# A change to a kernel

A Trainium2 kernel in raw Bass for eight cores. Each change is traced through the code before it is run; then its result is given, and at the end why.

## The inputs

The reference program's inputs, by name, type and shape, before any split over the cores:

~~~text
L0_attn_h_t: float32 [4, 1024, 128]
L0_attn_W_DQ: float32 [128, 32]
L0_attn_b_DQ: float32 [32]
L0_attn_W_UQ: float32 [32, 1024]
L0_attn_b_UQ: float32 [1024]
L0_attn_W_DKV: float32 [128, 32]
L0_attn_b_DKV: float32 [32]
L0_attn_W_UK: float32 [32, 1024]
L0_attn_b_UK: float32 [1024]
L0_attn_W_UV: float32 [32, 1024]
L0_attn_b_UV: float32 [1024]
L0_attn_W_QR: float32 [32, 256]
L0_attn_b_QR: float32 [256]
L0_attn_W_KR: float32 [128, 32]
L0_attn_b_KR: float32 [32]
L0_attn_W_O: float32 [1024, 128]
L0_attn_b_O: float32 [128]
L0_ffn_wqkv: float32 [2, 128, 1536]
L0_ffn_q_scale: float32 [2, 64]
L0_ffn_k_scale: float32 [2, 64]
L0_ffn_wo: float32 [2, 512, 128]
L0_ffn_ln_g: float32 [2, 128]
L0_ffn_ln_b: float32 [2, 128]
L0_ffn_w1: float32 [2, 128, 682]
L0_ffn_b1: float32 [2, 682]
L0_ffn_w2: float32 [2, 341, 128]
L0_ffn_b2: float32 [2, 128]
L0_c: float32 [4, 128]
L0_wmod: float32 [128, 768]
~~~

## The kernel

This version passes the check below. Parts that the changes do not touch are left out, as marked.

~~~python
from contextlib import ExitStack
import numpy as np
import concourse.bass as bass
from concourse import mybir
ALU = mybir.AluOpType
ACT = mybir.ActivationFunctionType
AX = mybir.AxisListType
F32 = mybir.dt.float32
F16 = mybir.dt.float16
BF16 = mybir.dt.bfloat16
P = 128
B, S, D = 4, 1024, 128
NCORES = 8
T, NT = 116, 5
NQ = T * NT
# ... lines 16 to 21 left out
H, DK, DC, DR = 8, 128, 32, 32
LAT = DC + DR
QK_SCALE = float(DK + DR) ** -0.5
# ... lines 25 to 30 left out
QQ = NQ // 4
STACK = P // DC
NQB = 3
SPLIT = 3 * DC
DEPTH, LH, LD, WIN = 2, 8, 64, 64
HALO = DEPTH * (WIN + 2)
assert OWN + TR * NR == S and NQ == OWN + LEAD and 2 * OWN + LEAD >= S + HALO and TOKENS == OWN + WIN
INNER = LH * LD
PAIRS = LH // 2
LOC_SCALE = 8.0
HID = D * 4 * 2 // 3
FC = 3
FCW = [P, P, HID - 2 * P]
FPAD = FC * P
NORM_FLOOR2 = 1e-24
LN_SHIFT = 20
MASKED = -1e30
NV = 3
EXP_LN = "natural_log_exp_and_others"
def columns(**widths):
    at, n = {}, 0
    for name, width in widths.items():
        at[name] = (n, width)
        n += width
    return at, n
EARLY, EARLY_W = columns(ident=P, ct=1, wcols=2 * D, wdown=P + SPLIT, bkv=1, bq=1, bv=DC, flag=1)
MLA_QK, MLA_QK_W = columns(uq=(DC + 1) * H, uk=DC * H)
MLA_VO, MLA_VO_W = columns(uv=(DC + 1) * H, o=D * H)
FFN, FFN_W = columns(wqkv=3 * INNER, qs=LD, ks=LD, wo=PAIRS * D, w1=2 * FPAD, b1=2 * FC, lng=1, lnb=1, w2=FC * D)
def wait(eng, sem, n):
    if n > 0:
        eng.wait_ge(sem, n)
class Bank:
    def __init__(self, ctx, nc, g, name, width=BANK):
        self.data = ctx.enter_context(nc.psum_tensor(name, [P, width], F32))
        self.full, self.free = g.sem(f"{name}_full"), g.sem(f"{name}_free")
# ... lines 67 to 70 left out
    def wait_free(self, pe, key):
        wait(pe, self.free, self.turns[key][1])
    def wait_full(self, eng, key, part=0):
        eng.wait_ge(self.full, self.turns[key][0] + part)
    def wait_read(self, eng, key, but=0):
        eng.wait_ge(self.free, self.turns[key][2] - but)
# ... lines 77 to 79 left out
def latent_keys(nc, g):
    with ExitStack() as ctx:
        sb, sem = g.sba, g.sem
# ... lines 83 to 102 left out
        x_in = [sem("x_own_in"), sem("x_rest_in")]
        early_in, mla_in, rows_in = sem("early_in"), sem("mla_qk_in"), sem("rows_in")
        exp_c, den = sb("exp_c", [P, 1]), sb("den", [P, 2])
        exp_done, silu_step, mod_mm, mod_ev = sem("exp_c_done"), sem("silu_step"), sem("mod_mm"), sem("mod_ev")
        stat_done, var_ln, rstd_raw, rstd_step, xn_done = (sem(n) for n in ("stat_done", "var_ln", "rstd_raw", "rstd_step", "xn_done"))
        xT_mm, hT_done, k_mm, cq_mm = (sem(n) for n in ("xT_mm", "hT_done", "k_mm", "cq_mm"))
        cq_hi, wq_mm, wq_hi, eps_set = (sem(n) for n in ("cq_hi", "wq_mm", "wq_hi", "eps_set"))
        g.k_mm = k_mm
        ones_set, thrice = sem("ones_set"), sem("thrice")
# ... lines 112 to 129 left out
        def _(pool):
            fills = [(g.k2[LAT:P, :], 0.0), (g.k2[LAT:LAT + 1, :], 1.0), (g.q2[LAT:P, :, :], 0.0)]
            fills += [(part, 0.0) for part in (g.hT[LD:P, :, 0:1], g.gT[LD:P, :, 0:1], g.kT[:, :, :, 0:WIN], g.v_mix[0:WIN, 0, :])]
# ... lines 133 to 138 left out
            pool.tensor_scalar(g.edge[:, :], ident, ec("flag")[:, 0:1], None, ALU.mult).then_inc(g.filled, 1)
        @block.vector
        def _(dve):
# ... lines 142 to 153 left out
            def deviations(k):
# ... lines 155 to 159 left out
                dve.scalar_tensor_tensor(out=half, in0=raw, scalar=-0.5, in1=raw, op0=ALU.mult, op1=ALU.mult).then_inc(rstd_step, 1)
                dve.wait_ge(rstd_step, 3 * k + 1)
                dve.tensor_tensor(prod, half, var, ALU.mult).then_inc(rstd_step, 1)
                dve.wait_ge(rstd_step, 3 * k + 2)
                dve.scalar_tensor_tensor(out=rstd[:, cols], in0=prod, scalar=1.5, in1=raw, op0=ALU.add, op1=ALU.mult).then_inc(rstd_step, 1)
            def modulation():
# ... lines 166 to 170 left out
                dve.tensor_tensor(g.silu_c[:, :], ec("ct"), den[:, 1:2], ALU.mult).then_inc(silu_step, 1)
            def normalise(k):
                dve.wait_ge(rstd_step, 3 * k + 3)
                for i in GROUPS[k]:
                    dve.tensor_scalar(xn[rows(i), i, :], x(i), mv[rows(i), i, 0:1], rstd[rows(i), i:i + 1],
                                      ALU.subtract, ALU.mult).then_inc(xn_done, 1)
            def query_weights():
                for n, full in enumerate((bank_wq[2 * DC:SPLIT, 0:H * DC].rearrange("p (h c) -> p h c", h=H), wqr[2 * DC:SPLIT])):
                    dve.wait_ge(wq_hi, n + 1)
                    for c in (n * DC, LAT + n * DC):
                        low = g.wq[2 * DC:SPLIT, :, c:c + DC]
                        dve.scalar_tensor_tensor(out=low, in0=full, scalar=QK_SCALE, in1=low, op0=ALU.mult, op1=ALU.subtract).then_inc(g.wq_lo, 1)
# ... lines 183 to 188 left out
            def modulation_operand():
                dve.wait_ge(silu_step, 3)
                dve.tensor_scalar(g.silu_cb[:, :], g.ones[:, :], g.silu_c[:, 0:1], None, ALU.mult).then_inc(g.cb_done, 1)
# ... lines 192 to 202 left out
        def _(act):
            act.preload_act_table_set(EXP_LN)
            def modulation():
                act.wait_ge(early_in, 16)
                act.activation(exp_c[:, :], ec("ct"), ACT.Exp, scale=-1.0).then_inc(exp_done, 1)
            def deviations(k):
# ... lines 209 to 211 left out
                act.activation(lnv[:, cols], mv[:, cols, 1], ACT.Ln, bias=g.eps[:, 0:1]).then_inc(var_ln, 1)
                act.wait_ge(var_ln, k + 1)
                act.activation(newton[:, 1, cols], lnv[:, cols], ACT.Exp, scale=-0.5).then_inc(rstd_raw, 1)
            def modulation_columns():
                act.wait_ge(mod_mm, 1)
                act.activation(mod_cols[:, :], bank_wq[:, BANK - 2:BANK], ACT.Identity)
                act.activation(scale1[:, :], bank_wq[:, BANK - 1:BANK], ACT.Identity, bias=1.0).then_inc(mod_ev, 1)
            def modulate(n, cols, bank, turned):
                act.wait_ge(xT_mm, turned)
                act.wait_ge(mod_ev, 1)
                act.activation(hT[:, cols], bank[:, 0:cols.stop - cols.start], ACT.Identity, bias=mod_cols[:, 0:1],
                               scale=scale1[:, 0:1]).then_inc(hT_done, 1)
            def repeat_weights():
                act.wait_ge(mla_in, 16)
                act.activation(wuq3[:, :, :].rearrange("p h (n c) -> p h n c", c=DC), wuq[:, :, None, 0:DC].to_broadcast([P, H, SPLIT // DC, DC]),
                               ACT.Identity).then_inc(thrice, 1)
            def absorbed():
                act.wait_ge(wq_mm, 1)
                act.wait_ge(rows_in, 32)
                for n, full in enumerate((bank_wq[0:SPLIT, 0:H * DC].rearrange("p (h c) -> p h c", h=H), wqr)):
                    act.activation(both(n), full[:, :, None, :].to_broadcast([SPLIT, H, 2, DC]), ACT.Identity, scale=QK_SCALE).then_inc(wq_hi, 1)
                for c in (0, LAT):
                    act.activation(g.bq[c:c + DC, :], bank_wq[0:DC, H * DC:H * DC + H], ACT.Identity, scale=QK_SCALE)
                    bias = act.activation(g.bq[c + DC:c + LAT, :], bqr[c + DC:c + LAT, :], ACT.Identity, scale=QK_SCALE)
                bias.then_inc(g.bq_set, 1)
            def queries():
                for j in range(2):
                    act.wait_ge(cq_mm, j + 1)
                    act.activation(g.cq[:, QDOWN[j]], bank_cq[j][0:SPLIT, 0:QDOWN[j].stop - QDOWN[j].start], ACT.Identity,
                                   bias=ec("bq")[0:SPLIT, :]).then_inc(cq_hi, 1)
# ... lines 242 to 295 left out
HEAD_AT = dict(
# ... lines 297 to 308 left out
    divide=((30.53,), (33.92,), (45.11,), (52.53,), (69.64,), (83.77,), (100.97,), (108.09,)))
# ... lines 310 to 312 left out
OTHER_AT = dict(
# ... lines 314 to 329 left out
    bias=-18.20)
# ... lines 331 to 333 left out
def head_order():
    out = []
    put = lambda at, name, *which: out.append((at, len(out), name, which))
    for name, heads in HEAD_AT.items():
        for u, times in enumerate(heads):
            for i, at in enumerate(times):
                if name in ("query", "rows", "place", "invert", "divide"):
# ... lines 341 to 350 left out
def latent_heads(nc, g):
    with ExitStack() as ctx:
        sb, sem = g.sba, g.sem
# ... lines 354 to 359 left out
        bank_s, bank_o = (s0, s1), (o0, o1)
# ... lines 361 to 365 left out
        neg_max = sb("neg_max", [P, 2, NT], F16)
# ... lines 367 to 369 left out
        sums, inverse, o_stack = sb("sums", [P, 2, 2, NQ]), sb("inverse", [P, QQ]), sb("o_stack", [P, H // STACK, NQ])
        mc = lambda n, w: g.mla[:, MLA_VO[n][0]:MLA_VO[n][0] + MLA_VO[n][1]].rearrange("p (h w) -> p h w", w=w)
        wuv, wout = mc("uv", DC + 1), mc("o", D)
        bank_wov, bank_mod, bank_bias = bank_s[0][:, 0:H // STACK * D], bank_s[1], bank_s[0][:, BANK // 2:BANK // 2 + D]
        bank_last = (None, *bank_s)
        gain = sb("gain", [P, DEPTH, 2, LD])
        stats = sb("stats2", [P, LT, 6])
        lnv, raw, var, half, prod = (sb(n, [P, LT]) for n in ("lnv2", "raw2", "var2", "half2", "prod2"))
        centred = sem("centred")
        stat_done, var_ln, rstd_raw, rstd_step, val_mm, val_ev = (sem(n) for n in ("stat2", "var_ln2", "rstd_raw2", "rstd_step2", "val_mm", "val_ev"))
        q_hi, bias_done = sem("q_hi"), sem("bias_done")
        s_mm, exp_done, pv_mm, sum_mm, sum_step = (sem(n) for n in ("s_mm", "exp_done", "pv_mm", "sum_mm", "sum_step"))
        ident_set = sem("ident_set")
        inverted, divided, last_mm, last_add = (sem(n) for n in ("inverted", "divided", "last_mm", "last_add"))
        bias_gated, x_biased, wov_gated, gain_done = (sem(n) for n in ("bias_gated", "x_biased", "wov_gated", "gain_done"))
        mod_mm, wov_mm, bias_mm, mod_ev, wov_ev, gate_step, gated = (
            sem(n) for n in ("mod_rows_mm", "wov_mm", "bias_mm", "mod_rows_ev", "wov_ev", "gate_step", "gated"))
# ... lines 387 to 391 left out
        adds, added = 0, {}
        for u in range(H):
            for part in SUMS[u]:
                for t in part:
                    if len(part) > 1:
                        added[u * KT + t] = adds + max(t - part.start, 1)
# ... lines 398 to 411 left out
        def _(pe):
# ... lines 413 to 433 left out
            def max_rows(u):
# ... lines 435 to 441 left out
                for t in range(NT):
                    row = LAT + 32 * (t // 4)
                    mm = pe.matmul(pair.data[row:row + 1, (t % 4) * T:(t % 4 + 1) * T], neg_max[0:T, u % 2, t:t + 1], ident_h[0:T, 0:T],
                                   start=True, stop=True)
                mm.then_inc(pair.full, 1)
            def scores(u, c):
# ... lines 448 to 457 left out
                wait(pe, exp_done, n - NSB + 1)
                half, tile = CHUNKS[c]
                cols = QSPLIT[1 if tile is None else 0]
                for i, t in enumerate(range(half * REST, (half + 1) * REST) if tile is None else (tile,)):
                    out = bank_s[n % NSB][:, i * T:(i + 1) * T] if tile is None else bank_s[n % NSB][:, 0:4 * T]
# ... lines 463 to 465 left out
            def values(u, t):
                if t == 0:
                    wait(pe, divided, u + 1 - NOB)
# ... lines 469 to 474 left out
            def sum_weights(u, n):
                part = SUMS[u][n]
                if len(part) > 1:
                    pe.wait_ge(sum_step, added[u * KT + part[-1]])
                else:
                    pe.wait_ge(exp_done, u * NCH + chunk_of[part[0]] + 1)
                of = sums[:, u % 2, n, :] if len(part) > 1 else probs[:, part[0], :]
# ... lines 482 to 484 left out
                if n == len(SUMS[u]) - 1:
                    mm.then_inc(sum_mm, 1)
                    if u == H - 1:
                        keep_warm(pe, g, bank_s[0], 9)
# ... lines 489 to 520 left out
            def absorb_bias():
# ... lines 522 to 524 left out
                for h in range(H):
                    mm = pe.matmul(bank_bias, wuv[:, h, DC:DC + 1].to_broadcast([P, P]), wout[:, h, :], start=(h == 0), stop=(h == H - 1))
                mm.then_inc(bias_mm, 1)
            run(dict(score=scores, weigh=values, max=max_scores, query=queries, rows=max_rows, sum=sum_weights, output=output,
                     values=latent_values, rows0=lambda: modulation_rows((0, 1)), rows1=lambda: modulation_rows((2, 3)),
                     absorb0=lambda: absorb_values(range(0, H // 2)), absorb1=lambda: absorb_values(range(H // 2, H)),
                     bias=absorb_bias))
        @block.scalar
        def _(act):
            def high_keys(j):
                act.wait_ge(g.k_mm, j + 1)
                act.activation(g.k1[:, j * BANK:(j + 1) * BANK], g.bank_k[j][:, :], ACT.Identity, bias=bkv).then_inc(g.k_hi, 1)
            def upper_keys():
                act.wait_ge(g.k_mm, 2)
                act.activation(g.k3[LAT:P, :], g.bank_k[1][LAT:P, :], ACT.Identity, bias=bkv[LAT:P, :]).then_inc(g.k3_done, 1)
            def key_copies(j):
                act.wait_ge(g.k_mm, j + 1)
                act.activation(g.k2[0:LAT, j * BANK:(j + 1) * BANK], g.bank_k[j][0:LAT, :], ACT.Identity, bias=bkv[0:LAT, :]).then_inc(g.k2_done, 1)
            def query_hi(u, j):
# ... lines 544 to 547 left out
                act.activation(q1[:, u % NQB, QSPLIT[j]], pair.data[:, j * BANK:j * BANK + width(j)], ACT.Identity, bias=g.bq[:, u:u + 1]).then_inc(q_hi, 1)
            def exps(u, c):
# ... lines 550 to 553 left out
                if u >= 1:
                    before = (u - 1) * KT + tiles[-1]
                    act.wait_ge(pv_mm, max(WEIGH_TURN[u - 1, t] for t in tiles))
                    wait(act, sum_step, max(added.get(before - i, 0) for i in range(len(tiles) + 1)))
                    if any(len(part) == 1 and part[0] in tiles for part in SUMS[u - 1]):
                        act.wait_ge(sum_mm, u)
                if tile is None:
                    out, of = probs[:, tiles[0]:tiles[-1] + 1, QSPLIT[1]], bank_s[n % NSB][:, 0:4 * T].rearrange("p (t n) -> p t n", n=T)
                else:
                    out, of = probs[:, tile, QSPLIT[0]], bank_s[n % NSB][:, 0:4 * T]
# ... lines 564 to 580 left out
            def deviations(i):
                tiles = slice(PARTS[LAST][i].start, PARTS[LAST][i].stop)
                act.wait_ge(stat_done, 2 * tiles.stop)
                act.activation(lnv[:, tiles], g.mv2[:, tiles, 1], ACT.Ln, bias=g.eps[:, 0:1]).then_inc(var_ln, 1)
                act.wait_ge(var_ln, i + 1)
                act.activation(raw[:, tiles], lnv[:, tiles], ACT.Exp, scale=-0.5).then_inc(rstd_raw, 1)
# ... lines 587 to 589 left out
        def _(dve):
# ... lines 591 to 604 left out
            def maximum(u, t):
                pair = pair_of["max", u, t]
                pair.wait_full(dve, ("max", u, t))
                dve.tensor_reduce(neg_max[0:T, u % 2, t:t + 1], pair.data[0:T, :], AX.X, ALU.max, negate=True).then_inc(pair.free, 1)
            def invert(u):
                dve.wait_ge(sum_mm, u + 1)
                wait(dve, divided, u)
                dve.reciprocal(inverse[:, :], bank_o[u % NOB][:, sum_part]).then_inc(inverted, 1)
            def divide(u):
                dve.wait_ge(inverted, u + 1)
                head = slice(u % STACK * DC, (u % STACK + 1) * DC)
                for j in range(4):
                    rows = slice(DC * j, DC * (j + 1))
                    div = dve.tensor_tensor(o_stack[head, u // STACK, j * QQ:(j + 1) * QQ], bank_o[u % NOB][rows, o_part], inverse[rows, :], ALU.mult)
# ... lines 619 to 632 left out
            def rows_of(i):
# ... lines 634 to 647 left out
                for t in part:
                    dve.scalar_tensor_tensor(out=g.r[:, t, :], in0=g.x[:, t, :], scalar=g.mv2[:, t, 0:1], in1=g.mod[:, 2, :],
                                             op0=ALU.subtract, op1=ALU.mult).then_inc(centred, 1)
                dve.wait_ge(rstd_raw, i + 1)
                dve.scalar_tensor_tensor(out=half[:, tiles], in0=raw[:, tiles], scalar=-0.5, in1=raw[:, tiles], op0=ALU.mult, op1=ALU.mult).then_inc(rstd_step, 1)
                dve.wait_ge(rstd_step, 3 * i + 1)
                dve.tensor_tensor(prod[:, tiles], half[:, tiles], var[:, tiles], ALU.mult).then_inc(rstd_step, 1)
                dve.wait_ge(rstd_step, 3 * i + 2)
                dve.scalar_tensor_tensor(out=g.rstd2[:, tiles], in0=prod[:, tiles], scalar=1.5, in1=raw[:, tiles], op0=ALU.add, op1=ALU.mult).then_inc(rstd_step, 1)
                dve.wait_ge(rstd_step, 3 * i + 3)
                for t in part:
                    dve.wait_ge(centred, t + 1)
                    dve.scalar_tensor_tensor(out=g.r[:, t, :], in0=g.r[:, t, :], scalar=g.rstd2[:, t:t + 1], in1=g.mod[:, 1, :],
                                             op0=ALU.mult, op1=ALU.add).then_inc(g.rows_ready, 1)
            def latent_values():
                dve.wait_ge(val_mm, 1)
                dve.tensor_tensor(g.val[:, :, 0:DC], bank_o[0][:, 0:KT * DC].rearrange("p (t c) -> p t c", c=DC),
                                  bv[:, None, :].to_broadcast([P, KT, DC]), ALU.add).then_inc(val_ev, 1)
            def bias():
# ... lines 667 to 669 left out
            run(dict(low0=lambda: low_keys(0), low1=lambda: low_keys(1), query_lo=query_lo, reduce=maximum, bias_add=bias, values_out=latent_values,
                     invert=invert, divide=divide, add=lambda stack, i: add_output(stack, i) if stack < LAST else None))
# ... lines 672 to 674 left out
        def _(pool):
            def gate(n):
# ... lines 677 to 679 left out
                pool.tensor_scalar(sgn[:, :], row, 0.0, 2.0, ALU.is_ge, ALU.mult).then_inc(gate_step, 1)
# ... lines 681 to 683 left out
                pool.tensor_tensor(mag[:, :], sgn[:, :], row, ALU.mult).then_inc(gate_step, 1)
# ... lines 685 to 687 left out
                pool.tensor_tensor(row, sgn[:, :], mag[:, :], ALU.mult).then_inc(gate_step, 1)
# ... lines 689 to 694 left out
            def gate_output():
# ... lines 696 to 698 left out
                pool.tensor_tensor(g.wov[:, :, :], g.wov[:, :, :], g.mod[:, 0:1, :].to_broadcast([P, H // STACK, D]), ALU.mult).then_inc(wov_gated, 1)
                pool.tensor_tensor(bias_g[:, :], out_bias[:, :], g.mod[:, 0, :], ALU.mult).then_inc(bias_gated, 1)
                pool.wait_ge(bias_gated, 1)
                pool.tensor_tensor(g.x[:, :, :], g.x[:, :, :], bias_g[:, None, :].to_broadcast([P, LT, D]), ALU.add).then_inc(x_biased, 1)
            def gains():
                pool.wait_ge(g.ffn_in, 16 * (DEPTH + 3))
                for l in range(DEPTH):
                    for i, n in enumerate(("qs", "ks")):
                        pool.tensor_scalar(gain[:, l, i, :], g.ffn_col(l, n), (LOC_SCALE, 1.0)[i], None, ALU.mult).then_inc(gain_done, 1)
                pool.wait_ge(gain_done, 2 * DEPTH)
            def rotary_cos(l, i):
                pool.tensor_tensor(g.rope_l[:, l, :, i, :], g.rope[:, :, i, :], gain[:, l, i:i + 1, :].to_broadcast([P, LT, LD]), ALU.mult)
            def rotary_sin(l, i):
                half = LD // 2
                for j in range(2):
                    to, of = slice(j * half, (j + 1) * half), slice((1 - j) * half, (2 - j) * half)
                    pool.tensor_tensor(g.rope_l[:, l, :, 2 + i, to], g.rope[:, :, 2 + i, to],
                                       gain[:, l, i:i + 1, of].to_broadcast([P, LT, half]), ALU.mult).then_inc(g.prepared, 1)
            def gate_down():
                w2 = g.ffn_col(DEPTH - 1, "w2").rearrange("p (c d) -> p c d", d=D)
                pool.tensor_tensor(w2, w2, g.mod[:, 3:4, :].to_broadcast([P, FC, D]), ALU.mult).then_inc(g.prepared, 1)
# ... lines 720 to 728 left out
            for u in range(H):
                if u >= 2:
                    pool.wait_ge(sum_mm, u - 1)
                for n, part in enumerate(SUMS[u]):
                    for t in part[1:]:
                        pool.wait_ge(exp_done, u * NCH + chunk_of[t] + 1)
                        wait(pool, sum_step, steps)
                        before = probs[:, t - 1, :] if t == part[1] else sums[:, u % 2, n, :]
                        pool.tensor_tensor(sums[:, u % 2, n, :], before, probs[:, t, :], ALU.add).then_inc(sum_step, 1)
# ... lines 738 to 740 left out
TILE_AT = dict(
    q=(0.83, 7.47, 12.79, 20.34, 26.50, 51.53, 73.32, 78.55, 93.09, 100.09),
    k=(-0.11, 9.43, 12.65, 24.55, 31.84, 55.65, 75.98, 82.56, 93.95, 103.54),
    v=(6.65, 10.56, 14.37, 26.23, 38.50, 58.54, 77.85, 86.12, 97.77, 102.48),
    q_out=(1.70, 6.64, 15.99, 24.71, 29.43, 54.00, 73.79, 80.20, 97.60, 101.07),
    k_out=(3.57, 8.23, 14.58, 25.40, 32.62, 54.05, 74.57, 83.40, 98.89, 109.53),
    v_out=(4.92, 11.83, 19.66, 27.85, 40.99, 64.71, 78.52, 89.32, 99.24, 110.14),
    rot_q=(2.46, 8.77, 15.68, 23.45, 32.99, 53.97, 75.96, 82.43, 97.18, 101.29),
    rot_k=(4.18, 10.70, 17.75, 24.93, 37.31, 55.78, 77.56, 84.83, 98.70, 109.76),
    sin_q=(-13.04, 15.96, 26.02, 35.77, 41.60, 55.13, 75.32, 84.14, 96.98, 103.81),
    sin_k=(4.53, 10.54, 12.36, 32.77, 46.42, 57.67, 78.20, 85.41, 97.85, 107.96),
    add_q=(7.01, 18.15, 27.70, 38.17, 44.78, 57.36, 79.67, 84.88, 98.23, 107.16),
    add_k=(9.62, 16.84, 25.69, 36.54, 48.57, 58.58, 79.86, 91.29, 101.34, 110.37),
# ... lines 754 to 760 stand in the diff
    qT_out=(11.03, 27.09, 30.74, 40.88, 52.38, 66.33, 85.86, 91.10, 111.92, 114.40),
    kT_out=(13.95, 20.11, 30.79, 45.17, 53.43, 65.87, 84.33, 93.48, 108.15, 115.84),
    score=(13.66, 26.22, 32.63, 46.43, 57.21, 65.24, 88.13, 95.72, 111.90, 116.56),
    weigh=(26.65, 35.97, 44.43, 59.05, 70.52, 80.31, 102.75, 108.74, 121.99, 125.78),
    o_out=(32.64, 37.63, 48.21, 62.06, 71.03, 81.39, 108.23, 113.31, 124.21, 130.89),
    proj=(34.44, 40.77, 48.29, 64.87, 71.54, 82.32, 111.10, 112.08, 125.56, 127.53),
    x_out=(34.76, 44.25, 49.47, 69.25, 72.92, 84.60, 113.08, 113.38, 124.54, 129.41),
# ... lines 768 to 773 stand in the diff
    turn=((21.03, 25.72), (30.80, 34.01), (40.34, 42.26), (54.41, 57.42), (60.17, 65.74), (72.43, 76.06), (96.02, 100.07), (103.04, 103.58), (118.76, 119.83), (122.48, 125.13)),
    turn_out=((22.97, 24.02), (33.54, 34.72), (41.58, 45.12), (54.01, 59.33), (62.72, 67.40), (72.97, 78.59), (97.55, 99.83), (103.98, 106.68), (119.32, 121.47), (123.32, 124.47)))
GROUP_AT = dict(
    turn_x=(38.07, 50.71, 75.04, 93.17, 112.40, 128.53),
    turn_x_out=(36.85, 52.64, 74.18, 94.42, 115.69, 133.40),
    turn_x_shift=(36.13, 51.44, 73.87, 94.93, 113.58, 130.76),
    mean=(39.36, 52.32, 76.93, 95.51, 116.33, 128.92),
    cen=(38.98, 55.68, 76.78, 95.33, 116.20, 131.66),
    cen2=(38.39, 55.03, 75.73, 98.78, 119.65, 134.01),
    var=(39.87, 57.60, 77.61, 96.75, 118.89, 132.07),
    rstd=(40.40, 55.80, 78.21, 99.18, 120.83, 135.60),
    hn=(43.32, 60.63, 80.08, 99.85, 122.04, 132.18),
    down=(49.73, 71.31, 90.63, 111.04, 133.25, 140.91),
# ... lines 787 to 798 left out
SHIFT_AT = dict(
    shift=(7.60, 9.90),
    shift_add=(7.90, 11.80))
HIDDEN_GROUPS = [[(0,), (1, 2), (3, 4)], [(0,), (1, 2), (3, 4)]]
class Tile:
    def __init__(self, n):
        self.n, self.l, self.t, self.two = n, n // LT, n % LT, n % 2
# ... lines 806 to 846 left out
        for i, at in enumerate(times):
            put(at, name, i + 1)
    return [(name, which) for _, _, name, which in sorted(out)]
def local_layers(nc, g):
    with ExitStack() as ctx:
        sb = lambda n, s, d=F32: ctx.enter_context(nc.sbuf_tensor(f"local_{n}", s, d))
        sem = lambda n: g.sem(f"local_{n}")
        ident = g.early[:, 0:P]
        sc1, a0, bank_f, sc0, bank_t, bank_p, a1, bank_o = (Bank(ctx, nc, g, f"bank_{n}") for n in ("sc1", "a0", "f", "sc0", "t", "p", "a1", "ol"))
        bank_a, bank_s = (a0, a1), (sc0, sc1)
        hT, gT, kT, v_now, v_mix, mean_w, hid, edge = g.hT, g.gT, g.kT, g.v_now, g.v_mix, g.mean_w, g.hid, g.edge
        qk, sq = sb("qk", [P, 2, 2, LH, LD]), sb("sq", [P, 2, 2, LH, LD])
        ssq, lnq, rinv_raw = sb("ssq", [P, 2, 2, LH]), sb("lnq", [P, 2 * LH]), sb("rinv_raw", [P, 2, 2, LH])
# ... lines 860 to 866 stand in the diff
        cen, cen2, lnv, rstd, hn = (sb(n, [P, W]) for n in ("cen", "cen2", "lnv", "rstd", "hn"))
        gated = sb("gated", [P, D])
# ... lines 869 to 878 stand in the diff
        col = g.ffn_col
        wqkv, w1, b1 = (lambda l: col(l, "wqkv")), (lambda l: col(l, "w1")), (lambda l: col(l, "b1"))
        wo = lambda l: col(l, "wo").rearrange("p (c d) -> p c d", d=D)
        w2 = lambda l: col(l, "w2").rearrange("p (c d) -> p c d", d=D)
        flat = lambda a: a.rearrange("p h d -> p (h d)")
        grid = lambda a: a.rearrange("p (c n) -> p c n", c=PAIRS)
        stages_in_order = local_order()
        a_of, a_uses = {}, 0
        f_of = {}
        for grp in GROUPS:
            last = grp is GROUPS[-1]
            for name in ("turn_x", "mean", "var"):
                f_of[name, grp.m] = bank_t if last else bank_f
            for n in range(len(grp.shares)):
                f_of["up", grp.m, n] = (bank_t, bank_s[0])[n % 2] if last else bank_f
            f_of["down", grp.m] = bank_s[1] if last else bank_f
        for name, which in stages_in_order:
# ... lines 896 to 899 left out
            elif name in ("qT", "kT"):
                bank_t.use((name, which[0].n), 1)
            elif name == "score":
                for h in range(2):
                    bank_s[h].use(which[0].n, 1)
# ... lines 905 to 927 left out
        def _(pe):
# ... lines 929 to 941 left out
                    f_of["down", LOAD_AFTER[i]].wait_read(pe, ("down", LOAD_AFTER[i]))
                bank_f.wait_free(pe, ("load", i))
                turn_rows(bank_f, tiles)
            def project(t, name, columns):
                bank = a_of[name, t.n]
                bank_f.wait_read(pe, ("load", LOAD_OF[t.n]))
                bank.wait_free(pe, (name, t.n))
                pe.matmul(bank.data[:, :], hT[:, t.l, t.own], wqkv(t.l)[:, columns * INNER:(columns + 1) * INNER],
                          start=True, stop=True).then_inc(bank.full, 1)
            def shift(l):
                pe.wait_ge(g.ffn_in, 16 * (DEPTH + 3))
                bank_f.wait_free(pe, ("shift", l))
                for c in range(2 * FC):
# ... lines 955 to 961 stand in the diff
                mm.then_inc(bank_t.full, 1)
            def score(t):
                bank_t.wait_read(pe, ("qT", t.n))
                bank_t.wait_read(pe, ("kT", t.n))
                for h in range(2):
                    bank_s[h].wait_free(pe, t.n)
                    pe.matmul(grid(bank_s[h].data[:, :]), g.ident_bf[:, :], g.mask[:, min(t.t, 1):min(t.t, 1) + 1, :].to_broadcast([P, PAIRS, P]),
                              start=True, stop=False)
                for p in range(PAIRS):
                    for w in range(2):
                        for h in range(2):
                            dims = slice(h * LD, (h + 1) * LD)
                            mm = pe.matmul(bank_s[h].data[w * WIN:(w + 1) * WIN, p * P:(p + 1) * P], qT[dims, t.two, p, w * WIN:(w + 1) * WIN],
                                           kT[dims, t.l, p, t.keys[w]], start=False, stop=(p == PAIRS - 1))
                            if p == PAIRS - 1 and w == 1:
                                mm.then_inc(bank_s[h].full, 1)
            def turn(t, h):
                pe.wait_ge(p_norm[h], t.n + 1)
                bank_p.wait_free(pe, (t.n, h))
                for p in range(PAIRS):
                    mm = pe.transpose(bank_p.data[:, p * P:(p + 1) * P], probs[:, t.two, h, p, :], ident)
                mm.then_inc(bank_p.full, 1)
            def weigh(t):
# ... lines 985 to 987 left out
                pe.wait_ge(v_shift[t.two], 32 * (t.n // 2 + 1))
                bank_o.wait_free(pe, t.n)
                for p in range(PAIRS):
                    for w, value in enumerate((v_mix, v_now)):
                        for h in range(2):
                            head = slice((2 * p + h) * LD, (2 * p + h + 1) * LD)
                            mm = pe.matmul(bank_o.data[h * LD:(h + 1) * LD, p * P + w * WIN:p * P + (w + 1) * WIN], value[:, t.n % NV, head],
                                           pT[:, t.two, h, p, w * WIN:(w + 1) * WIN], start=True, stop=True)
                mm.then_inc(bank_o.full, 1)
            def proj(t):
# ... lines 998 to 1000 left out
                for c in range(PAIRS):
                    mm = pe.matmul(bank.data[:, 0:D], oT[:, t.two, c, :], wo(t.l)[:, c, :], start=(c == 0), stop=(c == PAIRS - 1))
# ... lines 1003 to 1018 left out
            def up(grp, i):
# ... lines 1020 to 1022 left out
                for n, (side, c) in enumerate(grp.shares[i]):
                    at = (c + FC * side) * P
                    mm = pe.matmul(bank.data[:, n * grp.w:(n + 1) * grp.w], w1(grp.l)[:, at:at + P], hn[:, 0:grp.w], start=True, stop=True)
# ... lines 1026 to 1052 left out
            run(dict(load=warm_after(load, 2), q=lambda t: project(t, "q", 0), k=lambda t: project(t, "k", 1), v=warm_after(lambda t: project(t, "v", 2), 2),
                     qT=warm_after(lambda t: turn_heads(t, "qT", 0), 4), kT=warm_after(lambda t: turn_heads(t, "kT", 1), 3), shift=warm_shift, score=warm_score, turn=turn,
                     weigh=weigh, proj=proj, turn_x=warm_after(turn_x, 3), mean=warm_after(mean, 3), var=warm_after(var, 5), up=up, down=down))
        @block.scalar
        def _(act):
            def load_out(i):
# ... lines 1059 to 1061 left out
                act.activation(hT[0:LD, l, tiles[0] * P:tiles[0] * P + n], bank_f.data[0:LD, 0:n], ACT.Identity).then_inc(bank_f.free, 1)
            def copy_out(t, name, i):
                bank = a_of[name, t.n]
                bank.wait_full(act, (name, t.n))
                wait(act, sin_done[i], (t.n - 1) * 2)
                wait(act, ssq_raw[i], t.n - 1)
                act.activation(flat(qk[:, t.two, i]), bank.data[:, :], ACT.Identity).then_inc(copied[i], 1)
                act.activation(flat(sq[:, t.two, i]), bank.data[:, :], ACT.Square).then_inc(bank.free, 1)
# ... lines 1070 to 1073 left out
                act.activation(v_now[:, t.n % NV, :], bank.data[:, :], ACT.Identity).then_inc(bank.free, 1)
            def rnorm(t):
                act.wait_ge(ssq_done, t.n + 1)
                wait(act, rinv_raw_done, t.n)
                act.activation(lnq[:, :], ssq[:, t.two].rearrange("p i h -> p (i h)"), ACT.Ln, scale=float(2 ** LN_SHIFT)).then_inc(ln_done, 1)
                act.wait_ge(ln_done, t.n + 1)
                wait(act, newton_step, (t.n - 1) * 3)
                act.activation(rinv_raw[:, t.two].rearrange("p i h -> p (i h)"), lnq[:, :], ACT.Exp, scale=-0.5, bias=g.ln_shift[:, 0:1]).then_inc(rinv_raw_done, 1)
            def qT_out(t):
                bank_t.wait_full(act, ("qT", t.n))
                if t.n >= 2:
                    for h in range(2):
                        bank_s[h].wait_full(act, t.n - 2)
# ... lines 1087 to 1099 stand in the diff
                if t.n >= 2:
                    a_of["proj", t.n - 2].wait_full(act, ("proj", t.n - 2))
                act.activation(flat(oT[:, t.two]), bank_o.data[:, :], ACT.Identity).then_inc(bank_o.free, 1)
            def turn_x_out(grp):
                bank = f_of["turn_x", grp.m]
                bank.wait_full(act, ("turn_x", grp.m))
                act.activation(gT[0:LD, grp.l, grp.own], bank.data[0:LD, 0:grp.w], ACT.Identity).then_inc(bank.free, 1)
            def cen2_(grp):
                bank = f_of["mean", grp.m]
                bank.wait_read(act, ("mean", grp.m))
                act.activation(cen2[:, 0:grp.w], cen[:, 0:grp.w], ACT.Square).then_inc(sq_done, 1)
            def rstd_(grp):
                bank = f_of["var", grp.m]
                bank.wait_full(act, ("var", grp.m))
                act.activation(lnv[:, 0:grp.w], bank.data[:, 0:grp.w], ACT.Ln, bias=g.eps[:, 0:1]).then_inc(bank.free, 1)
                bank.wait_read(act, ("var", grp.m))
                act.activation(rstd[:, 0:grp.w], lnv[:, 0:grp.w], ACT.Exp, scale=-0.5).then_inc(rstd_done, 1)
            def gelu(grp, i):
# ... lines 1118 to 1122 left out
                for n, c in gates:
                    bank.wait_full(act, ("up", grp.m, i))
                    act.activation(gel[:, c, 0:grp.w], bank.data[:, n * grp.w:(n + 1) * grp.w], ACT.Gelu,
                                   bias=b1(grp.l)[:, FC + c:FC + c + 1]).then_inc(bank.free, 1)
# ... lines 1127 to 1131 left out
        def _(dve):
            def load_shift(i):
# ... lines 1134 to 1136 left out
                dve.tensor_copy(hT[LD:P, l, at:at + n], bank_f.data[LD:P, 0:n]).then_inc(bank_f.free, 1)
            def rotate(t, name, i):
# ... lines 1139 to 1142 left out
                dve.tensor_tensor(rot[:, t.two, i], bank.data[:, :].rearrange("p (h d) -> p h d", d=LD),
                                  g.rope_l[:, t.l, t.t:t.t + 1, i, :].to_broadcast([P, LH, LD]), ALU.mult).then_inc(bank.free, 1)
                wait(dve, ln_done, t.n - 1)
                dve.tensor_reduce(ssq[:, t.two, i, :], sq[:, t.two, i], AX.X, ALU.add).then_inc(ssq_raw[i], 1)
            def sum_k(t):
                for i in range(2):
                    dve.wait_ge(ssq_raw[i], t.n + 1)
                dve.tensor_scalar(ssq[:, t.two], ssq[:, t.two], NORM_FLOOR2, None, ALU.max).then_inc(ssq_done, 1)
            def newton_(t):
                both = lambda a: a.rearrange("p i h -> p (i h)")
                raw, half, prod = both(rinv_raw[:, t.two]), newton[:, 0, :], newton[:, 1, :]
                dve.wait_ge(rinv_raw_done, t.n + 1)
                dve.scalar_tensor_tensor(out=half, in0=raw, scalar=-0.5, in1=raw, op0=ALU.mult, op1=ALU.mult).then_inc(newton_step, 1)
# ... lines 1156 to 1168 stand in the diff
            def maximum(t, h):
                bank = bank_s[h]
                bank.wait_full(dve, t.n)
# ... lines 1172 to 1177 stand in the diff
                dve.reciprocal(rsum[:, t.two, h, :], sums[:, t.two, h, :]).then_inc(rsum_done[h], 1)
            def turn_out(t, h):
                bank_p.wait_full(dve, (t.n, h))
                weighed(dve, t.n - 2)
                dve.tensor_copy(flat(pT[:, t.two, h]), bank_p.data[:, :]).then_inc(bank_p.free, 1)
            def x_out(t):
                bank = a_of["proj", t.n]
                bank.wait_full(dve, ("proj", t.n))
                dve.tensor_tensor(g.r[:, t.t, :], g.r[:, t.t, :], bank.data[:, 0:D], ALU.add).then_inc(bank.free, 1)
            def turn_x_shift(grp):
                bank = f_of["turn_x", grp.m]
                bank.wait_full(dve, ("turn_x", grp.m))
                dve.tensor_copy(gT[LD:P, grp.l, grp.own.start + 1:grp.own.stop + 1], bank.data[LD:P, 0:grp.w]).then_inc(bank.free, 1)
            def shift_add(l):
                bank_f.wait_full(dve, ("shift", l))
                dve.tensor_tensor(b1(l), bank_f.data[:, 0:2 * FC], b1(l), ALU.add).then_inc(bank_f.free, 1)
            def cen_(grp):
                bank = f_of["mean", grp.m]
                bank.wait_full(dve, ("mean", grp.m))
                dve.tensor_tensor(cen[:, 0:grp.w], gT[:, grp.l, grp.own], bank.data[:, 0:grp.w], ALU.subtract).then_inc(bank.free, 1)
            def hn_(grp):
# ... lines 1199 to 1202 left out
                dve.scalar_tensor_tensor(out=hn[:, 0:grp.w], in0=cen[:, 0:grp.w], scalar=col(grp.l, "lng"), in1=rstd[:, 0:grp.w],
                                         op0=ALU.mult, op1=ALU.mult).then_inc(hn_done, 1)
            def hidden(grp, i):
                bank = f_of["up", grp.m, i]
                values = [(n, c) for n, (side, c) in enumerate(grp.shares[i]) if side == 0]
                if values:
# ... lines 1209 to 1215 left out
                        bank.wait_read(dve, ("up", grp.m, i), but=len(values))
                    for n, c in values:
                        w = FCW[c]
                        dve.scalar_tensor_tensor(out=hid[0:w, c, 0:grp.w], in0=bank.data[0:w, n * grp.w:(n + 1) * grp.w], scalar=b1(grp.l)[0:w, c:c + 1],
                                                 in1=gel[0:w, c, 0:grp.w], op0=ALU.add, op1=ALU.mult).then_inc(bank.free, 1)
            def r_out(grp):
                bank = f_of["down", grp.m]
                tiles = slice(grp.tiles[0], grp.tiles[-1] + 1)
                y = bank.data[:, 0:len(grp.tiles) * D].rearrange("p (t d) -> p t d", d=D)
                bank.wait_full(dve, ("down", grp.m))
                rows = g.r if grp.l + 1 < DEPTH else g.x
                if grp.l + 1 == DEPTH:
# ... lines 1228 to 1234 stand in the diff
            half = LD // 2
            def sin(t, i):
                pool.wait_ge(copied[i], t.n + 1)
                wait(pool, added_done[i], t.n - 1)
                for j in range(2):
                    to, of = slice(j * half, (j + 1) * half), slice((1 - j) * half, (2 - j) * half)
                    pool.tensor_tensor(rot_sin[:, t.two, i, :, to], qk[:, t.two, i, :, of],
                                       g.rope_l[:, t.l, t.t:t.t + 1, 2 + i, to].to_broadcast([P, LH, half]), ALU.mult).then_inc(sin_done[i], 1)
            def add(t, name, i):
# ... lines 1244 to 1253 stand in the diff
            def gate_x(t):
                if t.l + 1 == DEPTH:
                    a_of["proj", t.n].wait_read(pool, ("proj", t.n))
                    wait(pool, z_done, t.t)
                    pool.tensor_tensor(gated[:, :], g.r[:, t.t, :], g.mod[:, 3, :], ALU.mult).then_inc(z_scaled, 1)
# ... lines 1259 to 1265 stand in the diff
                here, after = t.n % NV, (t.n + 1) % NV
                a_of["v", t.n].wait_read(sp, ("v", t.n))
                weighed(sp, t.n + 1 - NV)
                sp.dma_start(v_mix[WIN:P, here, :], v_now[0:WIN, here, :]).then_inc(v_shift[t.two], 16)
                sp.dma_start(v_mix[0:WIN, after, :], v_now[WIN:P, here, :]).then_inc(v_shift[t.two], 16)
            def send(grp):
                f_of["down", grp.m].wait_read(sp, ("down", grp.m))
                for t in grp.tiles:
                    rows, to = (slice(P - WIN, P), 0) if t == 0 else (slice(0, P), t * P - WIN)
                    sp.dma_start(g.d["out"][to:to + rows.stop - rows.start], g.x[rows, t, :]).then_inc(out_sent, 16)
            for n in range(DEPTH * LT):
                shift_values(Tile(n))
# ... lines 1278 to 1283 left out
def adaln_block(nc, d):
    g = Shared()
    g.d = d
    with ExitStack() as ctx:
        sb = lambda n, s, dt=F32: ctx.enter_context(nc.sbuf_tensor(n, s, dt))
# ... lines 1289 to 1291 left out
        g.rope, g.rope_l = sb("rope", [P, LT, 4, LD]), sb("rope_l", [P, DEPTH, LT, 4, LD])
# ... lines 1293 to 1298 left out
        g.kT = sb("kT", [P, DEPTH, PAIRS, WIN + TOKENS])
        g.v_now, g.v_mix = sb("v_now", [P, NV, INNER]), sb("v_mix", [P, NV, INNER])
        g.edge, g.mean_w, g.hid = sb("edge", [P, P]), sb("mean_w", [P, P]), sb("hid", [P, FC, GROUP_W])
        g.sem = lambda n: ctx.enter_context(nc.semaphore(n))
        g.mla_in, g.ffn_in, g.filled, g.prepared, g.rows_ready = (g.sem(n) for n in ("mla_vo_in", "ffn_in", "filled", "prepared", "rows_ready"))
        g.wq_lo, g.cq_lo, g.k_lo, g.k2_done, g.k3_done = (g.sem(n) for n in ("wq_lo", "cq_lo", "k_lo", "k2_done", "k3_done"))
        g.k_hi, g.bq_set, g.cb_done = (g.sem(n) for n in ("k_hi", "bq_set", "cb_done"))
        g.block = ctx.enter_context(nc.Block())
        with ExitStack() as attention:
            sba = g.sba = lambda n, s, dt=F32: attention.enter_context(nc.sbuf_tensor(n, s, dt))
# ... lines 1309 to 1317 left out
def constants(start):
    half = np.arange(0, LD, 2, dtype=np.float32)
    inv_freq = (1.0 / np.float32(10000.0) ** (half / LD)).astype(np.float32)
    t = np.arange(start - WIN, start + OWN, dtype=np.float32)
    freqs = np.concatenate([t[:, None] * inv_freq] * 2, axis=1)
    base = (half + np.float32(0.4 * LD)) / np.float32(1.4 * LD)
    power = (t - S // 2) / np.float32(WIN // 2)
    scale = np.concatenate([base[None, :] ** power[:, None]] * 2, axis=1).astype(np.float32)
    sign = np.where(np.arange(LD) < LD // 2, np.float32(-1), np.float32(1))
    cos, sin = np.cos(freqs), np.sin(freqs) * sign
    rope = np.stack([cos * scale, cos / scale, sin * scale, sin / scale], axis=1).astype(np.float32)
    rope = np.ascontiguousarray(rope.reshape(LT, P, 4, LD).transpose(1, 0, 2, 3))
# ... lines 1330 to 1333 left out
    mask = np.stack([np.where(seen & ((key >= first_key) | (n > 0)), 0.0, MASKED) for n in range(2)], axis=1)
    flag = ((np.arange(P) >= WIN - (LEAD if start > 0 else 0)) * 1.0).astype(np.float32)
    return rope, mask, flag
def kernel(**inputs):
# ... lines 1338 to 1358 left out
    def layer(l):
# ... lines 1360 to 1362 left out
        return cat(ff["wqkv"][l], np.tile(ff["q_scale"][l], (P, 1)), np.tile(ff["k_scale"][l], (P, 1)),
                   ff["wo"][l].reshape(PAIRS, P, D).transpose(1, 0, 2).reshape(P, -1), w1, b1.reshape(2 * FC, P).T,
# ... lines 1365 to 1386 left out
~~~

## The check

Each version is built for the chip and then run in the instruction-level simulator with its race detector on. The run must end, and the outputs must be finite and agree with the reference within bounds. A version can fail by a data race, a semaphore race, a deadlock, NaN or inf, wrong values, a read of memory that it has not written, or a refusal by the build. The simulator fills memory that was never written with NaN and refuses most reads of bytes that still belong to an earlier tile. The race detector takes semaphore waits and drains, with what follows from them, as order. Queue order serves between TensorE's matmuls and transposes, except in the row-tile case below; on another engine it does not order a compute instruction's write after an earlier compute instruction's read, whatever the distance. It also counts as data races, when nothing orders them, two engines on one PSUM bank and 32-partition quadrant, reads included; two matmuls from different row tiles of one tiling mode into one bank and quadrant; and two Pool instructions in which different Q7 cores both read or both write the same 16 partitions, the cores being counted from each operand's start partition. A wait on an engine's compute instruction covers its earlier compute instructions. Most reads of SBUF or PSUM bytes last written under another tensor's name are refused, padding included.

## Change 1, to the kernel above

~~~diff
--- before.py
+++ after.py
@@ -754,7 +754,6 @@
     sum_k=(7.07, 11.29, 19.36, 27.12, 38.56, 58.71, 77.64, 88.32, 100.66, 110.93),
     rnorm=(8.02, 13.02, 19.04, 27.23, 38.22, 59.92, 79.43, 88.65, 104.20, 112.12),
     newton=(8.33, 13.63, 22.16, 29.06, 40.03, 61.83, 81.44, 88.66, 104.64, 112.83),
-    norm_q=(9.33, 22.09, 29.07, 38.49, 44.83, 60.48, 80.78, 88.11, 106.95, 110.17),
     norm_k=(13.31, 18.63, 28.11, 42.87, 50.84, 62.43, 82.79, 92.99, 105.50, 114.29),
     qT=(11.12, 24.25, 29.71, 41.44, 50.34, 63.99, 85.99, 90.76, 110.32, 113.93),
     kT=(13.51, 15.66, 27.25, 43.83, 51.79, 61.45, 82.80, 91.34, 107.41, 114.00),
@@ -768,6 +767,7 @@
     gate_x=(36.46, 36.70, 42.29, 72.37, 77.42, 91.71, 115.89, 116.94, 125.66, 126.43))
 HALF_AT = dict(
     maximum=((17.60, 18.77), (26.47, 27.27), (34.71, 35.83), (45.94, 46.66), (58.16, 58.18), (66.85, 69.12), (89.84, 90.56), (97.50, 98.61), (112.93, 113.57), (118.67, 119.67)),
+    scale=((17.63, 18.80), (26.50, 27.30), (34.74, 35.86), (45.97, 46.69), (58.19, 58.21), (66.88, 69.15), (89.87, 90.59), (97.53, 98.64), (112.96, 113.60), (118.70, 119.70)),
     exp=((16.52, 17.89), (27.10, 28.00), (34.33, 34.34), (48.41, 49.19), (58.47, 59.89), (68.17, 72.82), (89.96, 94.08), (100.79, 101.36), (114.05, 118.17), (120.48, 121.56)),
     divide=((18.02, 22.28), (29.08, 32.14), (37.78, 40.32), (49.42, 51.24), (60.22, 60.72), (69.37, 72.70), (93.23, 94.86), (100.28, 102.74), (114.34, 118.88), (121.03, 122.43)),
     share=((23.18, 23.31), (30.38, 34.26), (38.78, 39.11), (51.00, 57.26), (59.52, 65.10), (67.98, 73.21), (93.03, 96.27), (103.90, 104.78), (110.94, 122.19), (122.33, 123.43)),
@@ -860,7 +860,7 @@
         newton, rinv = sb("newton", [P, 2, 2 * LH]), sb("rinv", [P, 2, 2, LH])
         rot, rot_sin = sb("rot", [P, 2, 2, LH, LD]), sb("rot_sin", [P, 2, 2, LH, LD])
         qT = sb("qT", [P, 2, PAIRS, P])
-        neg_max, sums, rsum = (sb(n, [P, 2, 2, PAIRS]) for n in ("neg_max", "sums", "rsum"))
+        neg_max, shift_max, sums, rsum = (sb(n, [P, 2, 2, PAIRS]) for n in ("neg_max", "shift_max", "sums", "rsum"))
         probs, pT = sb("probs", [P, 2, 2, PAIRS, P]), sb("pT", [P, 2, 2, PAIRS, P])
         oT = sb("oT", [P, 2, PAIRS, P])
         W = GROUP_W
@@ -869,10 +869,12 @@
         gel = sb("gel", [P, FC, W])
         v_shift = [sem(f"v_shift{i}") for i in range(2)]
         of_qk = lambda n: [sem(f"{n}_{i}") for i in "qk"]
-        copied, cos_done, sin_done, added_done, ssq_raw, unit_done = (of_qk(n) for n in ("copied", "cos_done", "sin_done", "added", "ssq_raw", "unit_done"))
+        copied, cos_done, sin_done, added_done, ssq_raw = (of_qk(n) for n in ("copied", "cos_done", "sin_done", "added", "ssq_raw"))
+        k_unit = sem("k_unit")
+        q_norm = lambda t, h: rinv[:, t.two, 0, :].rearrange("p (c s) -> p s c", s=2)[:, h, :]
         ssq_done, ln_done, rinv_raw_done, newton_step = (sem(n) for n in ("ssq_done", "ln_done", "rinv_raw_done", "newton_step"))
         of_half = lambda n: [sem(f"{n}{h}") for h in range(2)]
-        max_done, rsum_done, p_norm = (of_half(n) for n in ("max_done", "rsum_done", "p_norm"))
+        max_done, max_scaled, rsum_done, p_norm = (of_half(n) for n in ("max_done", "max_scaled", "rsum_done", "p_norm"))
         z_scaled, z_done = (sem(n) for n in ("z_scaled", "z_done"))
         sq_done, rstd_done, hn_done = (sem(n) for n in ("sq_done", "rstd_done", "hn_done"))
         out_sent = sem("out_sent")
@@ -955,7 +957,10 @@
                     mm = pe.matmul(bank_f.data[:, c:c + 1], w1(l)[:, c * P:(c + 1) * P], col(l, "lnb"), start=True, stop=True)
                 mm.then_inc(bank_f.full, 1)
             def turn_heads(t, name, i):
-                pe.wait_ge(unit_done[i], t.n + 1)
+                if name == "qT":
+                    pe.wait_ge(added_done[0], t.n + 1)
+                else:
+                    pe.wait_ge(k_unit, t.n + 1)
                 bank_t.wait_free(pe, (name, t.n))
                 for c in range(PAIRS):
                     mm = pe.transpose(bank_t.data[:, c * P:(c + 1) * P], flat(rot[:, t.two, i])[:, c * P:(c + 1) * P], ident)
@@ -1087,13 +1092,13 @@
                 act.activation(qT[:, t.two], grid(bank_t.data[:, :]), ACT.Identity).then_inc(bank_t.free, 1)
             def exp(t, h):
                 bank = bank_s[h]
-                act.wait_ge(max_done[h], t.n + 1)
+                act.wait_ge(max_scaled[h], t.n + 1)
                 if t.n >= 2:
                     bank_p.wait_full(act, (t.n - 2, h))
                 wait(act, rsum_done[h], t.n - 1)
                 for p in range(PAIRS):
                     ex = act.activation(probs[:, t.two, h, p, :], bank.data[:, p * P:(p + 1) * P], ACT.Exp,
-                                        bias=neg_max[:, t.two, h, p:p + 1], accum_out=sums[:, t.two, h, p:p + 1])
+                                        scale=q_norm(t, h)[:, p:p + 1], bias=shift_max[:, t.two, h, p:p + 1], accum_out=sums[:, t.two, h, p:p + 1])
                 ex.then_inc(bank.free, 1)
             def o_out(t):
                 bank_o.wait_full(act, t.n)
@@ -1156,13 +1161,15 @@
                 dve.wait_ge(newton_step, t.n * 3 + 1)
                 dve.tensor_tensor(prod, half, both(ssq[:, t.two]), ALU.mult).then_inc(newton_step, 1)
                 dve.wait_ge(newton_step, t.n * 3 + 2)
-                wait(dve, unit_done[0], t.n - 1)
+                if t.n >= 2:
+                    for h in range(2):
+                        bank_s[h].wait_read(dve, t.n - 2)
                 dve.scalar_tensor_tensor(out=both(rinv[:, t.two]), in0=prod, scalar=1.5, in1=raw, op0=ALU.add, op1=ALU.mult).then_inc(newton_step, 1)
             def norm_k(t):
                 dve.wait_ge(newton_step, t.n * 3 + 3)
                 dve.wait_ge(added_done[1], t.n + 1)
                 dve.tensor_tensor(rot[:, t.two, 1], rot[:, t.two, 1], rinv[:, t.two, 1, :, None].to_broadcast([P, LH, LD]),
-                                  ALU.mult).then_inc(unit_done[1], 1)
+                                  ALU.mult).then_inc(k_unit, 1)
             def kT_out(t):
                 bank_t.wait_full(dve, ("kT", t.n))
                 dve.tensor_copy(kT[:, t.l, :, WIN + t.own.start:WIN + t.own.stop], grid(bank_t.data[:, :])).then_inc(bank_t.free, 1)
@@ -1172,6 +1179,9 @@
                 if t.n >= 2:
                     bank.wait_read(dve, t.n - 2)
                 dve.tensor_reduce(neg_max[:, t.two, h, :], grid(bank.data[:, :]), AX.X, ALU.max, negate=True).then_inc(max_done[h], 1)
+            def scale_max(t, h):
+                dve.wait_ge(max_done[h], t.n + 1)
+                dve.tensor_tensor(shift_max[:, t.two, h, :], neg_max[:, t.two, h, :], q_norm(t, h), ALU.mult).then_inc(max_scaled[h], 1)
             def divide(t, h):
                 bank_s[h].wait_read(dve, t.n)
                 wait(dve, p_norm[h], t.n - 1)
@@ -1228,7 +1238,7 @@
                     dve.wait_ge(z_done, grp.tiles[-1] + 1)
                 dve.tensor_tensor(rows[:, tiles, :], rows[:, tiles, :], y, ALU.add).then_inc(bank.free, 1)
             run(dict(rows=g.rows_of, load_shift=load_shift, rot_q=lambda t: rotate(t, "q", 0), rot_k=lambda t: rotate(t, "k", 1), sum_k=sum_k, newton=newton_, norm_k=norm_k,
-                     kT_out=kT_out, maximum=maximum, divide=divide, turn_out=turn_out, x_out=x_out, turn_x_shift=turn_x_shift, cen=cen_, hn=hn_, shift_add=shift_add,
+                     kT_out=kT_out, maximum=maximum, scale=scale_max, divide=divide, turn_out=turn_out, x_out=x_out, turn_x_shift=turn_x_shift, cen=cen_, hn=hn_, shift_add=shift_add,
                      hidden=hidden, r_out=r_out))
         @block.gpsimd
         def _(pool):
@@ -1244,10 +1254,6 @@
                 pool.wait_ge(sin_done[i], t.n * 2 + 2)
                 a_of[name, t.n].wait_read(pool, (name, t.n))
                 pool.tensor_tensor(flat(rot[:, t.two, i]), flat(rot[:, t.two, i]), flat(rot_sin[:, t.two, i]), ALU.add).then_inc(added_done[i], 1)
-            def norm_q(t):
-                pool.wait_ge(added_done[0], t.n + 1)
-                pool.wait_ge(newton_step, t.n * 3 + 3)
-                pool.tensor_tensor(rot[:, t.two, 0], rot[:, t.two, 0], rinv[:, t.two, 0, :, None].to_broadcast([P, LH, LD]), ALU.mult).then_inc(unit_done[0], 1)
             def share(t, h):
                 pool.wait_ge(rsum_done[h], t.n + 1)
                 pool.tensor_tensor(probs[:, t.two, h], probs[:, t.two, h], rsum[:, t.two, h, :, None].to_broadcast([P, PAIRS, P]), ALU.mult).then_inc(p_norm[h], 1)
@@ -1259,7 +1265,7 @@
                     pool.wait_ge(z_scaled, t.t + 1)
                     pool.tensor_tensor(g.x[:, t.t, :], g.x[:, t.t, :], gated[:, :], ALU.add).then_inc(z_done, 1)
             run(dict(sin_q=lambda t: sin(t, 0), add_q=lambda t: add(t, "q", 0), sin_k=lambda t: sin(t, 1), add_k=lambda t: add(t, "k", 1),
-                     norm_q=norm_q, share=share, gate_x=gate_x))
+                     share=share, gate_x=gate_x))
         @block.sync
         def _(sp):
             def shift_values(t):
~~~

### Trace

1. The hunks, in order.
- TILE_AT loses `norm_q`; HALF_AT gains `scale`, 0.03 after each `maximum`.
- A new SBUF tensor `shift_max` [P,2,2,PAIRS] appears.
- `unit_done` becomes one semaphore `k_unit`; `max_scaled[h]` is new; `q_norm` is a view of `rinv[:, t.two, 0, :]`.
- `turn_heads` waits on `added_done[0]` for q and on `k_unit` for k.
- `exp` waits on `max_scaled[h]`, takes `scale=q_norm` and bias `shift_max`.
- `newton_` swaps its `unit_done[0]` wait for two `bank_s[h].wait_read`; `norm_k` increments `k_unit`.
- `scale_max` is new on Vector; Pool's `norm_q` is removed.

2. Shape and head mapping. `rinv[:, t.two, 0, :]` holds 8 heads; "(c s) -> p s c" with s=2 and index h gives heads h, h+2, h+4, h+6. `score` puts pair p, half h in `bank_s[h]`, columns p*P, using dims h*LD of pair p, so head 2p+h. Column p of the view is head 2p+h. Query rows `w*WIN` are the token partitions on which `rinv` is kept. A [P,1] scale and a [P,1] bias are both legal for ACTIVATE. The mapping is right.

3. Does scale_max read finished data? `maximum` increments `max_done[h]`, and `scale_max` waits t+1. `rinv` needs `newton_step` 3t+3, which `norm_k` awaits. `norm_k(0)` at 13.31 precedes 17.63; `norm_k(5)` at 62.43 precedes 66.88; `norm_k(9)` at 114.29 precedes 118.70. Each stands earlier in the Vector queue, so the wait covers the read.

4. Can newton(t) overwrite `rinv[t.two]` under a reader? For t=2 the readers are `norm_k(0)`, `scale_max(0,h)` and `exp(0,h)`. `bank_s[h].wait_read(dve, 0)` awaits the last exp of each half, which itself waited on `max_scaled`. `norm_k(0)` finished before `k_unit`, the k transpose and score 0. All three are ordered.

5. `shift_max` and `neg_max` reuse. `maximum(2,h)` waits for `bank_s` read of tile 0, hence for exp(0,h), the reader of `shift_max`, and through `max_scaled` for `scale_max(0,h)`, the reader of `neg_max`. The writes at tile 2 follow those reads; the same holds at tile 9 against tile 7.

6. Could the new wait in newton deadlock? newton(2) at 22.16 needs exp(0), fed by scale 0 at 17.63 and 18.80. newton(3) at 29.06 needs exp(1,1) at 28.00 on Scalar, behind rnorm(3) at 27.23, which wants `newton_step` 6 from newton(1). newton(6) at 81.44 needs exp(4) at 59.89; newton(9) at 112.83 needs exp(7) at 101.36. No printed edge turns back.

7. q transpose and the removed block. `norm_q` waited `added_done[0]` and `newton_step`; the PE now waits `added_done[0] >= t+1`, which is the final write of `rot[:, t.two, 0]`. Lines 1139-1142, where rotate guards reuse of `rot`, are left out, so the guard against the transpose two tiles back cannot be read. Nothing printed contradicts it.

8. What does the scale do to masked scores? The mask is added by matmul with `MASKED = -1e30` before exp. Before, the bias was minus the row maximum on the same numbers. Now both pass through `rinv`. For an ordinary row with a visible key, maximum and scale are moderate, and a masked entry becomes hugely negative, so exp gives 0. That row is fine.

9. How large can `rinv` be? `ssq` is floored at `NORM_FLOOR2 = 1e-24`, so a zero q row gives 1/sqrt(1e-24) = 1e12. Do zero rows exist? `OWN` is 576 and `LEAD` is 4: `NQ` = 580, TOKENS = 640. `flag = arange(P) >= WIN - (LEAD if start > 0 else 0)` is 0 on rows 0..63 for start 0 and on 0..59 otherwise. `g.edge` is the identity times `flag`, the form that zeroes those columns of tile 0 when rows are turned into `hT`. The qkv projection is a matmul without bias, so q is exactly 0 there. The load's own choice of edge is in left-out lines, but `edge` has this purpose.

10. With a zero q row and at least one visible key, the maximum is 0, `shift_max` is 0 times 1e12 = 0, and masked entries go to exp of minus infinity, 0. Only a row with no visible key is dangerous.

11. Are there rows without a visible key? The mask for n = 0 needs `seen & (key >= first_key)`. Queries 0..63 of tile 0 sit in window w=0, whose 128 keys are the 64 zero-filled columns `g.kT[..., 0:WIN]` and the padding tokens 0..63. `first_key` exists to exclude padding. For start 0 no key of that window is real, so all 128 entries are -1e30. Lines 1330-1333 hold the exact definitions, yet the printed expression and `flag` agree on this.

12. Numbers for such a row: the maximum is -1e30, `neg_max` is +1e30. Before the change exp saw -1e30 + 1e30 = 0, giving uniform, finite weights. Now `scale_max` computes 1e30 * 1e12 = 1e42, above the fp32 limit of about 3.4e38, so `shift_max` is +inf. ACTIVATE then forms scale*in + bias with -1e30, 1e12 and +inf. The Trainium skill's ScalarE page gives that affine as one fused multiply-add: it yields +inf and exp +inf; with a rounded product it would be -inf + inf, NaN. Either way `sums` is not finite, and `divide` and `share` yield NaN by inf times 0.

13. Does it stay local? The NaN weights go through `pT`, `weigh` and `proj` into `g.r` on padding rows, and later matmul turns contract over rows, where zero times NaN is NaN. The inf already stands in `shift_max` at tile 0, before any of that.

14. Weighing. Ordering, space (64 extra bytes per partition) and head mapping hold on the printed lines. The forecast failure is the overflow at tile 0, half 0 in `scale_max`, on every schedule, provided that the left-out mask lines do blank the padding window. The left-out lines are the remaining doubt. The expected first failure is a non-finite value.

Verdict before the run: it produces NaN or inf (chance of passing: 22 in 100).

### Result

The version produced NaN or inf.

~~~text
NonfiniteError: dt.float32@bank_sc0_set:[[512, 128], [1, 128]]_scaled_and_biased has 6112 nonfinite elements, 37.3046875%
~~~

## Trying a fix

The message names the scaled and biased input of `exp` from `bank_sc0`: 6112 of 128 x 128 elements are nonfinite. That is 64 x 64 plus 63 + 62 + ... + 0, likely the masked previous window and the later keys of the 64 zero rows of tile 0. Each row then keeps a visible key, so its maximum and `shift_max` are 0; step 12's row without a key would give 8192. The floor `NORM_FLOOR2` makes their `rinv` 1e12. The change's `scale=q_norm(t, h)[:, p:p + 1]` multiplies `MASKED`, so -1e30 * 1e12 = -1e42 overflows, which step 10 took as harmless. A repair has to keep the product finite yet deeply negative. A smaller `MASKED` does so for all tiles, pairs and halves, and leaves the norm floor alone.

~~~diff
--- before.py
+++ after.py
@@ -45,5 +45,5 @@
 NORM_FLOOR2 = 1e-24
 LN_SHIFT = 20
-MASKED = -1e30
+MASKED = -1e20
 NV = 3
 EXP_LN = "natural_log_exp_and_others"
~~~

With -1e20 the largest masked product is about -1e32, inside fp32, and its exponential is 0. For ordinary rows, -1e20 times the inverse norm still lies far below every score. No wait, count or space changes. A row with no visible key would lose its exact cancellation, but the count 6112 speaks against one. The left-out guard in `rotate` and possible left-out uses of `MASKED` remain the risk, which is modest. Chance of passing: 84 in 100.

The patched version passed the check.

The patched version passed, which confirms that the scaled mask was the fault and that no second failure lay behind it; it was not run on a chip. It cures the fault: the product stays finite, no check is loosened, and masked weights are still 0. No overlap or part of the change is given up. That no row lacks a visible key is read from the count, since the mask lines are left out.

## Why change 1 failed

The rule, from the message: the simulator refuses a non-finite activation input, even where exp would return 0. Before the change the activation had no scale: `norm_q` had normalised q ahead of the matmul that adds the mask, so `MASKED` met only the row maximum and `rinv` never multiplied it.

On a chip, the Trainium skill's ScalarE page gives exp of -Inf as 0 (measured), after one fused multiply-add. With this pattern only the checker objects; the chip case is not run.

The trace in hindsight. The forecast of a non-finite value was right, but the path to it was mostly wrong. Step 9 found the 1e12 factor, but step 10 let the real fault go with "Only a row with no visible key is dangerous". Step 11's "all 128 entries are -1e30" guessed at left-out mask lines; 6112/128 = 47.75, so fully masked rows alone cannot give the count. Step 12's "`shift_max` is +inf" falls with it, and so do its non-finite `sums` and the NaN weights that step 13 carries into `g.r`. Step 13's "The inf already stands in `shift_max`" and step 14's "overflow at tile 0, half 0 in `scale_max`" place it wrongly: the message names the activation on `bank_sc0`. Steps 2 to 6 on head mapping and order stand, and the patched version shares those lines.

To carry over. When a per-row norm moves from an operand into an activation's scale, multiply the mask constant by the largest scale the floor allows, and test that product against fp32 range for zero rows, even where exp would yield 0.
